# A change to a kernel

A Trainium2 kernel in Tile for eight cores. Each change is traced through the code before it is run; then its result is given, and at the end why.

## The inputs

From the reference program:

~~~python
kernel_name = 'mk_seq_postln_d1_jaxref_r4_5dc73c'
_drawn_inputs = setup_float32
def setup_float32(seed: int=0):
    np.random.seed(seed)
    _w = jnp.asarray
    def _L0_attn_setup():
        import jax, jax.numpy as jnp
        import numpy as np
        B, L, D = (8, 1024, 256)
        key = jax.random.key(0)
        k1, k2, k3, k4, k5 = jax.random.split(key, 5)
        s = 1.0 / np.sqrt(D)
        return {'x': jax.random.normal(k1, (B, L, D), dtype=jnp.float32), 'Wg': jax.random.uniform(k2, (1, D), dtype=jnp.float32, minval=-s, maxval=s), 'bg': jax.random.uniform(k3, (1,), dtype=jnp.float32, minval=-s, maxval=s), 'Wout': jax.random.uniform(k4, (D, D), dtype=jnp.float32, minval=-s, maxval=s), 'bout': jax.random.uniform(k5, (D,), dtype=jnp.float32, minval=-s, maxval=s)}
    _L0_attn_in = _L0_attn_setup()
    def _L0_ffn_setup():
        import jax, jax.numpy as jnp
        import numpy as np
        DIM = 256
        def _reference_tuple_inner(x, W_r, W_k, W_v, mu_r, mu_k):
            B, T, C = x.shape
            x_prev = jnp.concatenate([jnp.zeros((B, 1, C), x.dtype), x[:, :-1, :]], axis=1)
            xr = mu_r * x + (1.0 - mu_r) * x_prev
            xk = mu_k * x + (1.0 - mu_k) * x_prev
            r = jax.nn.sigmoid(jnp.einsum('btc,dc->btd', xr, W_r))
            k = jnp.einsum('btc,dc->btd', xk, W_k)
            k_act = jnp.square(jax.nn.relu(k))
            out = r * jnp.einsum('btc,dc->btd', k_act, W_v)
            new_state = x[:, -1, :]
            return (out, new_state)
        key = jax.random.key(0)
        ks = jax.random.split(key, 6)
        B, T, C = (8, 512, DIM)
        x = jax.random.normal(ks[0], (B, T, C), dtype=jnp.float32)
        s = 1.0 / np.sqrt(C)
        W_r = jax.random.uniform(ks[1], (C, C), jnp.float32, -s, s)
        W_k = jax.random.uniform(ks[2], (C, C), jnp.float32, -s, s)
        W_v = jax.random.uniform(ks[3], (C, C), jnp.float32, -s, s)
        mu_r = jax.random.uniform(ks[4], (C,), jnp.float32)
        mu_k = jax.random.uniform(ks[5], (C,), jnp.float32)
        return {'x': x, 'W_r': W_r, 'W_k': W_k, 'W_v': W_v, 'mu_r': mu_r, 'mu_k': mu_k}
    _L0_ffn_in = _L0_ffn_setup()
    _d = {'L0_attn_x': _L0_attn_in['x'], 'L0_attn_Wg': _L0_attn_in['Wg'], 'L0_attn_bg': _L0_attn_in['bg'], 'L0_attn_Wout': _L0_attn_in['Wout'], 'L0_attn_bout': _L0_attn_in['bout'], 'L0_ffn_W_r': _L0_ffn_in['W_r'], 'L0_ffn_W_k': _L0_ffn_in['W_k'], 'L0_ffn_W_v': _L0_ffn_in['W_v'], 'L0_ffn_mu_r': _L0_ffn_in['mu_r'], 'L0_ffn_mu_k': _L0_ffn_in['mu_k']}
    _x0 = _d['L0_attn_x']
    _d['L0_attn_x'] = jax.random.normal(jax.random.fold_in(jax.random.key(0), 1), (2, 2048, 256), dtype=_x0.dtype)
    del _x0
    return _d
def setup_float32(seed=0):
    import zlib
    import numpy as np
    out = dict(_drawn_inputs(seed))
    spreads = {}
    factors = {'L0_ffn_W_r': 3.084, 'L0_ffn_mu_r': 6.452}
    for name, (base, spread) in spreads.items():
        noise = np.random.default_rng([zlib.crc32(name.encode()), seed]).standard_normal(out[name].shape)
        drawn = base * np.exp(spread * noise) if base else spread * noise
        out[name] = jnp.asarray(drawn.astype(out[name].dtype))
    for name, factor in factors.items():
        out[name] = (out[name] * factor).astype(out[name].dtype)
    return out
def setup_inputs():
    return {k: jnp.asarray(v).astype(jnp.bfloat16) for k, v in setup_float32(0).items()}
~~~

## The kernel

This version passes the check below.

~~~python
from contextlib import ExitStack
from concourse import bass, mybir
from concourse.libnrt import (
    PhysicalAddress,
    get_dma_mask_from_physical,
    logical_to_physical_core_id,
)
from concourse.masks import make_identity
BF = mybir.dt.bfloat16
F32 = mybir.dt.float32
ACT = mybir.ActivationFunctionType
OP = mybir.AluOpType
POOL = mybir.EngineType.Pool
SP = mybir.EngineType.SP
NODE = 128
P = 128
T = 512
C = 256
NT = 4
EPS = 1e-5
N_WARM = 4
def input_shard_spec():
    return {"L0_attn_x": ("core_a", ("core_b", "hbm"), None)}
def _phys(node_id_4):
    return [logical_to_physical_core_id(lg, node_id_4, trn_type="TRN2") for lg in range(NODE)]
def _mask(src, dst, taken, n):
    free = get_dma_mask_from_physical(src, dst) & ~taken
    es = [e for e in range(16) if free >> e & 1][:n]
    assert len(es) == n
    return sum(1 << e for e in es)
def kernel(tc, ins, outs):
    nc = tc.nc
    x = ins["L0_attn_x"]
    out = outs[0]
    n_arms = NODE if _phys(0) == _phys(1) else 4 * NODE
    H = T // 2
    with ExitStack() as es:
        cst = es.enter_context(tc.sbuf_pool(name="cst", bufs=1))
        sb = es.enter_context(tc.sbuf_pool(name="sb", bufs=1))
        wk = es.enter_context(tc.sbuf_pool(name="wk", bufs=3))
        psy = es.enter_context(tc.psum_pool(name="psy", bufs=1))
        ps = es.enter_context(tc.psum_pool(name="ps", bufs=5))
        es.enter_context(
            tc.manual_schedule(
                engines={
                    mybir.EngineType.PE,
                    mybir.EngineType.Activation,
                    mybir.EngineType.DVE,
                    mybir.EngineType.Pool,
                }
            )
        )
        def bank(shape, dt, name):
            return ps.tile(shape, dt, name=name, tag="ps")
        rcvE = sb.tile([3, C], BF, name="rcvE")
        rcvP = sb.tile([3, 2], F32, name="rcvP")
        rcvX = sb.tile([1, C], BF, name="rcvX")
        dumE = sb.tile([1, 3, C], BF, name="dumE")
        dumP = sb.tile([3, 2], F32, name="dumP")
        dumX = sb.tile([1, C], BF, name="dumX")
        gat = [sb.tile([P, 8, C], BF, name=f"gat{j}") for j in range(NT)]
        o = [sb.tile([P, C], BF, name=f"o{j}") for j in range(NT)]
        xn = sb.tile([P, NT, C], BF, name="xn")
        xv = x[0].rearrange("(j p) c -> p j c", p=P)
        for i in range(2):
            nc.sync.dma_start(out=xn[:, 2 * i : 2 * i + 2, :], in_=xv[:, 2 * i : 2 * i + 2, :])
        wg = cst.tile([P, 2], BF, name="wg")
        bg = cst.tile([P, 1], BF, name="bg")
        wnat = {}
        mus = {}
        def load_w(k):
            w = cst.tile([P, 2, C], BF, name="n_" + k)
            nc.sync.dma_start(out=w[:], in_=ins[k].rearrange("(h p) c -> p h c", p=P))
            wnat[k] = w
        def load_mu(k):
            m = cst.tile([P, 2], BF, name="b_" + k)
            nc.sync.dma_start(out=m[:], in_=ins[k].rearrange("(h p) -> p h", p=P))
            mus[k] = m
        load_w("L0_attn_Wout")
        load_w("L0_ffn_W_k")
        bout = cst.tile([1, C], BF, name="bout")
        nc.sync.dma_start(out=bout[:], in_=ins["L0_attn_bout"][None, :])
        load_mu("L0_ffn_mu_k")
        load_mu("L0_ffn_mu_r")
        load_w("L0_ffn_W_r")
        load_w("L0_ffn_W_v")
        warm = cst.tile([P, T], BF, name="warm")
        nc.vector.memset(warm[:], 0.0)
        scr = cst.tile([P, 1], F32, name="scr")
        nc.scalar.activation(scr[:], warm[:, 0:1], ACT.Sigmoid)
        nc.gpsimd.dma_start(out=wg[:], in_=ins["L0_attn_Wg"][0].rearrange("(h p) -> p h", p=P))
        nc.gpsimd.dma_start(out=bg[:], in_=ins["L0_attn_bg"][None, :].broadcast_to([P, 1]))
        imp = cst.tile([P, H], BF, name="imp")
        nc.vector.memset(imp[:, P:H], 0.0)
        make_identity(nc, imp[:, 0:P])
        ident = imp[:, 0:P]
        nc.vector.memset(rcvE[:], 0.0)
        nc.vector.memset(rcvP[:], 1.0)
        nc.vector.memset(rcvX[:], 0.0)
        ones = cst.tile([1, P], BF, name="ones")
        nc.vector.memset(ones[:], 1.0)
        mhalf = cst.tile([P, 1], F32, name="mhalf")
        nc.vector.memset(mhalf[:], -0.5)
        wps = psy.tile([P, T], F32, name="wps")
        def warm_pe(n, w=T):
            for _ in range(n):
                nc.tensor.matmul(wps[:, 0:w], warm[:, 0:P], warm[:, 0:w], start=True, stop=True)
        warm_pe(N_WARM)
        with tc.collective(
            replica_groups=[list(range(8))],
            shared_outs=[t[:] for t in (rcvE, rcvP, rcvX, dumE, dumP, dumX, *gat)],
            sems=3 + NT,
        ) as cc:
            semE, semP, semX = cc.sems[0:3]
            semG = cc.sems[3:]
            def arms(engines):
                for arm in tc.SwitchCoreId(engines, n=n_arms):
                    phys = _phys(arm.node_id_4 & 1)
                    r = arm.logical % 8
                    yield phys, arm.logical - r, r
            def send(phys, src, dst, out_ap, in_ap, sem, mask):
                pa = PhysicalAddress.from_phys(phys[dst])
                cc.remote_dma(out_ap, in_ap, remote_sem=sem, pid=pa.pnc, routing_id=pa.rid, dma_engine_mask=mask)
            xT = sb.tile([P, 2, T], BF, name="xT")
            def x_transpose(t):
                pt = bank([P, 2, H], BF, f"pt{t}")
                for h in range(2):
                    for i in range(2):
                        nc.tensor.transpose(
                            pt[:, h, i * P : (i + 1) * P], xn[:, 2 * t + i, h * P : (h + 1) * P], ident
                        )
                return pt
            def x_evac(t, pt):
                nc.scalar.copy(xT[:, 0, t * H : (t + 1) * H], pt[:, 0, :])
                nc.vector.tensor_copy(xT[:, 1, t * H : (t + 1) * H], pt[:, 1, :])
            wgb = cst.tile([P, 2, P], BF, name="wgb")
            fbg = cst.tile([P, 2], F32, name="fbg")
            for h in range(2):
                nc.gpsimd.tensor_copy(wgb[:, h, :], wg[:, h : h + 1].broadcast_to([P, P]))
            nc.gpsimd.tensor_copy(fbg[:, 0:1], bg[:])
            nc.gpsimd.tensor_scalar(fbg[:, 1:2], bg[:], -1.0, None, OP.mult)
            pt0 = x_transpose(0)
            x_evac(0, pt0)
            pt1 = x_transpose(1)
            x_evac(1, pt1)
            def w_transpose(k):
                pt = bank([P, 2, C], BF, "wpt")
                for i in range(2):
                    for q in range(2):
                        nc.tensor.transpose(pt[:, i, q * P : (q + 1) * P], wnat[k][:, q, i * P : (i + 1) * P], ident)
                return pt
            zp = []
            def gate_mm(t):
                z = bank([P, H], F32, f"z{t}")
                for h in range(2):
                    nc.tensor.matmul(z[:], wgb[:, h, :], xT[:, h, t * H : (t + 1) * H], start=h == 0, stop=h == 1)
                zp.append(z)
            a = sb.tile([P, T], F32, name="a")
            def gate_act(t):
                nc.scalar.activation(a[:, t * H : (t + 1) * H], zp[t][:], ACT.Sigmoid, bias=fbg[:, 1:2], scale=-1.0)
            gate_mm(0)
            gate_act(0)
            wop = w_transpose("L0_attn_Wout")
            woT = cst.tile([P, 2, C], BF, name="woT")
            nc.vector.tensor_copy(woT[:], wop[:])
            gate_mm(1)
            zc = bank([P, NT], F32, "zc")
            for j in range(NT):
                for h in range(2):
                    nc.tensor.matmul(
                        zc[:, j : j + 1], xT[:, h, j * P : (j + 1) * P], wg[:, h : h + 1], start=h == 0, stop=h == 1
                    )
            gate_act(1)
            g = sb.tile([P, NT], F32, name="g")
            nc.scalar.activation(g[:], zc[:], ACT.Sigmoid, bias=fbg[:, 0:1])
            A = [sb.tile([P, H if j % 2 == 0 else P], BF, name=f"A{j}") for j in range(NT)]
            def decay(j):
                lo = j * P
                n = A[j].shape[1]
                nc.vector.tensor_tensor_scan(A[j][:], a[:, lo : lo + n], imp[:, 0:n], 0.0, OP.mult, OP.add)
            for j in range(NT):
                decay(j)
            yb = [psy.tile([P, 2, C], F32, name=f"y{i}") for i in range(2)]
            y = [yb[j // 2][:, j % 2, :] for j in range(NT)]
            def acc(j, lhsT, rhs, start=False):
                nc.tensor.matmul(y[j], lhsT, rhs, start=start, stop=True, skip_group_check=True)
            def dec(i, j):
                off = (j - i) * P
                return A[i][:, off : off + P]
            for j in range(NT):
                acc(j, ident, xn[:, j, :], start=j % 2 == 0)
            xw = sb.tile([P, NT, C], BF, name="xw")
            xps = []
            for i in range(2):
                xp = bank([P, 2, C], F32, "xp")
                for u in range(2):
                    j = 2 * i + u
                    for h in range(2):
                        nc.tensor.matmul(xp[:, u, :], xT[:, h, j * P : (j + 1) * P], woT[:, h, :], start=h == 0, stop=h == 1)
                    xps.append(xp[:, u, :])
                for u in range(2):
                    j = 2 * i + u
                    nc.scalar.mul(xw[:, j, :], xps[j], g[:, j : j + 1])
            sc = sb.tile([1, 2, 3], BF, name="sc")
            nc.gpsimd.tensor_copy(sc[:, 0, :], a[0:1, 0:1].broadcast_to([1, 3]))
            pa = sb.tile([1, 1], F32, name="pa")
            nc.gpsimd.tensor_tensor(pa[:], a[0:1, 0:1], a[0:1, H : H + 1], OP.mult)
            nc.gpsimd.tensor_tensor(
                sc[:, 1, :], pa[:].broadcast_to([1, 3]), A[0][0:1, H - 1 : H].broadcast_to([1, 3]), OP.mult
            )
            for j in range(NT):
                acc(j, ones[:], bout[:])
            wkp = w_transpose("L0_ffn_W_k")
            ewA = bank([1, C], F32, "ewA")
            nc.tensor.matmul(ewA[:], A[0][:, H - 1 : H], xw[:, 0, :], start=True, stop=False)
            nc.tensor.matmul(ewA[:], A[1][:, P - 1 : P], xw[:, 1, :], start=False, stop=True)
            payA = sb.tile([1, C], BF, name="payA")
            nc.vector.tensor_scalar(payA[:], ewA[:], a[0:1, H : H + 1], None, OP.mult)
            for j in (0, 1):
                for i in range(0, j + 1):
                    acc(j, dec(i, j), xw[:, i, :])
            bc = bank([3, T], F32, "bc")
            nc.tensor.matmul(bc[:, 0:H], sc[:, 0, :], A[0][0:1, :], start=True, stop=True)
            nc.tensor.matmul(bc[:, H:T], sc[:, 1, :], A[2][0:1, :], start=True, stop=True)
            pp = sb.tile([3, 1], F32, name="pp")
            nc.vector.tensor_copy(pp[:], bc[:, T - 1 : T])
            ew = bank([1, C], F32, "ew")
            nc.tensor.matmul(ew[:], A[2][:, H - 1 : H], xw[:, 2, :], start=True, stop=False)
            nc.tensor.matmul(ew[:], A[3][:, P - 1 : P], xw[:, 3, :], start=False, stop=False)
            nc.tensor.matmul(ew[:], A[2][0:1, H - 1 : H], payA[:], start=False, stop=True)
            payE = sb.tile([1, C], BF, name="payE")
            nc.scalar.copy(payE[:], ew[:])
            for j in (2, 3):
                acc(j, A[2][0:1, (j - 2) * P : (j - 1) * P], payA[:])
            for phys, base, r in arms([POOL]):
                s, me = r % 4, base + r
                b4 = base + r - s
                taken = 0
                for d in (1, 2):
                    dst = b4 + (s + d) % 4
                    m = _mask(phys[me], phys[dst], taken, 1)
                    taken |= m
                    tgt = rcvP if s + d < 4 else dumP
                    if d == 1:
                        send(phys, me, dst, tgt[1:3, 0:1], pp[0:2, :], semP, m)
                    else:
                        send(phys, me, dst, tgt[2:3, 1:2], pp[0:1, :], semP, m)
                for d in (1, 2, 3):
                    dst = b4 + (s + d) % 4
                    m = _mask(phys[me], phys[dst], taken, 1)
                    taken |= m
                    tgt = rcvE[d - 1 : d, :] if s + d < 4 else dumE[0:1, d - 1, :]
                    send(phys, me, dst, tgt, payE[:], semE, m)
            for j in (2, 3):
                for i in range(2, j + 1):
                    acc(j, dec(i, j), xw[:, i, :])
            wrp = w_transpose("L0_ffn_W_r")
            m12 = {}
            for mk in ("L0_ffn_mu_k", "L0_ffn_mu_r"):
                mc = cst.tile([P, 2], F32, name="mc_" + mk)
                md = cst.tile([P, 2], F32, name="md_" + mk)
                nc.gpsimd.tensor_copy(mc[:], mus[mk][:])
                nc.gpsimd.tensor_scalar(md[:], mc[:], -1.0, 1.0, OP.mult, OP.add)
                m12[mk] = (mc, md)
            wk1 = cst.tile([P, 2, C], BF, name="wk1")
            wk2 = cst.tile([P, 2, C], BF, name="wk2")
            wr1 = cst.tile([P, 2, C], BF, name="wr1")
            wr2 = cst.tile([P, 2, C], BF, name="wr2")
            wvT = cst.tile([P, 2, C], BF, name="wvT")
            for m, w in enumerate((wk1, wk2)):
                for i in range(2):
                    nc.vector.tensor_scalar(w[:, i, :], wkp[:, i, :], m12["L0_ffn_mu_k"][m][:, i : i + 1], None, OP.mult)
            for m, w in enumerate((wr1, wr2)):
                for i in range(2):
                    nc.scalar.mul(w[:, i, :], wrp[:, i, :], m12["L0_ffn_mu_r"][m][:, i : i + 1])
            wvp = w_transpose("L0_ffn_W_v")
            nc.scalar.copy(wvT[:], wvp[:])
            cc.wait_inc(semP, 2, acquire=[rcvP[:], dumP[:]])
            cAc = sb.tile([3, T], BF, name="cAc")
            nc.vector.tensor_scalar(cAc[:], bc[:], rcvP[:, 0:1], rcvP[:, 1:2], OP.mult, OP.mult)
            cc.wait_inc(semE, 3, acquire=[rcvE[:], dumE[:]])
            warm_pe(2)
            L = (0, 1, 3, 2)
            for j in L:
                acc(j, cAc[:, j * P : (j + 1) * P], rcvE[:])
            warm_pe(4)
            def stats(src):
                st = wk.tile([P, 6], F32, name="st")
                mv = wk.tile([P, 2], F32, name="mv")
                nc.vector.bn_stats(st[:], src)
                nc.vector.bn_aggr(mv[:], st[:])
                rs = wk.tile([P, 1], F32, name="rs")
                nc.vector.tensor_scalar(rs[:], mv[:, 1:2], EPS, None, OP.add)
                rq = wk.tile([P, 1], F32, name="rq")
                nc.gpsimd.tensor_tensor(rq[:], rs[:], mhalf[:], OP.pow)
                return mv, rq
            x1 = sb.tile([P, NT, C], BF, name="x1")
            x1T = sb.tile([P, 2, T + 2], BF, name="x1T")
            st1 = {}
            def bn1(j):
                st1[j] = stats(y[j])
            def norm1(j):
                mv, rs = st1[j]
                nm = wk.tile([P, 1], F32, name="nm")
                nc.vector.tensor_scalar(nm[:], mv[:, 0:1], rs[:], -1.0, OP.mult, OP.mult)
                nc.scalar.activation(x1[:, j, :], y[j], ACT.Identity, bias=nm[:], scale=rs[:])
            def tr1(j):
                pt = bank([P, 2, P], BF, "x1pt")
                for h in range(2):
                    nc.tensor.transpose(pt[:, h, :], x1[:, j, h * P : (h + 1) * P], ident)
                nc.scalar.copy(x1T[:, :, 2 + j * P : 2 + (j + 1) * P], pt[:])
            def send_x():
                for phys, base, r in arms([POOL]):
                    s, me = r % 4, base + r
                    dst = base + r - s + (s + 1) % 4
                    tgt = rcvX if s < 3 else dumX
                    send(phys, me, dst, tgt[:], x1[P - 1 : P, 3, :], semX, _mask(phys[me], phys[dst], 0, 1))
            def halo():
                cc.wait_inc(semX, 1, acquire=[rcvX[:], dumX[:]])
                hp = bank([P, 2], F32, "hp")
                for h in range(2):
                    nc.tensor.matmul(hp[:, h : h + 1], rcvX[:, h * P : (h + 1) * P], ones[:, 0:1], start=True, stop=True)
                nc.scalar.copy(x1T[:, :, 1:2], hp[:])
            kps, rps, kas, rgs, vps, st2, y2s = {}, {}, {}, {}, {}, {}, {}
            def mm_k(j):
                cur = [x1T[:, h, 2 + j * P : 2 + (j + 1) * P] for h in range(2)]
                prv = [x1T[:, h, 1 + j * P : 1 + (j + 1) * P] for h in range(2)]
                kp = bank([P, 2, P], F32, "kp")
                for q in range(2):
                    n = 0
                    for w, s_ in ((wk1, cur), (wk2, prv)):
                        for h in range(2):
                            nc.tensor.matmul(kp[:, q, :], w[:, h, q * P : (q + 1) * P], s_[h], start=n == 0, stop=n == 3)
                            n += 1
                rp = bank([P, C], F32, "rp")
                n = 0
                for w, s_ in ((wr1, cur), (wr2, prv)):
                    for h in range(2):
                        nc.tensor.matmul(rp[:], s_[h], w[:, h, :], start=n == 0, stop=n == 3)
                        n += 1
                kps[j], rps[j] = kp, rp
            def act_k(j):
                kr = wk.tile([P, 2, P], BF, name="kr")
                ka = wk.tile([P, 2, P], BF, name="ka")
                nc.scalar.activation(kr[:], kps[j][:], ACT.Relu)
                nc.scalar.activation(ka[:], kr[:], ACT.Square)
                rg = wk.tile([P, C], F32, name="rg")
                nc.scalar.activation(rg[:], rps[j][:], ACT.Sigmoid)
                kas[j], rgs[j] = ka, rg
            def mm_v(j):
                vp = bank([P, C], F32, "vp")
                for q in range(2):
                    nc.tensor.matmul(vp[:], kas[j][:, q, :], wvT[:, q, :], start=q == 0, stop=q == 1)
                vps[j] = vp
            def dve_y(j):
                rv = wk.tile([P, C], BF, name="rv")
                nc.vector.tensor_tensor(rv[:], vps[j][:], rgs[j][:], OP.mult)
                y2 = wk.tile([P, C], BF, name="y2")
                nc.vector.tensor_tensor(y2[:], rv[:], x1[:, j, :], OP.add)
                y2s[j] = y2
                st2[j] = stats(y2[:])
            def norm2(j):
                mv, rs = st2[j]
                nc.vector.tensor_scalar(o[j][:], y2s[j][:], mv[:, 0:1], rs[:], OP.subtract, OP.mult)
                for phys, base, r in arms([POOL]):
                    me = base + r
                    if r:
                        send(
                            phys, me, base, gat[j][:, r, :], o[j][:], semG[j],
                            get_dma_mask_from_physical(phys[me], phys[base]),
                        )
            bn1(0)
            bn1(1)
            norm1(0)
            tr1(0)
            bn1(3)
            norm1(1)
            tr1(1)
            bn1(2)
            norm1(3)
            mm_k(1)
            send_x()
            act_k(1)
            tr1(3)
            norm1(2)
            mm_v(1)
            tr1(2)
            dve_y(1)
            mm_k(2)
            act_k(2)
            norm2(1)
            mm_k(3)
            mm_v(2)
            dve_y(2)
            act_k(3)
            halo()
            norm2(2)
            mm_k(0)
            mm_v(3)
            dve_y(3)
            act_k(0)
            norm2(3)
            mm_v(0)
            dve_y(0)
            norm2(0)
            outv = out.rearrange("b (s j p) c -> j p (b s) c", s=4, j=NT, p=P)
            for phys, base, r in arms([POOL, SP]):
                if r == 0:
                    total = sum(get_dma_mask_from_physical(phys[base + q], phys[base]).bit_count() for q in range(1, 8))
                    for j in (1, 2, 3, 0):
                        nc.sync.dma_start(out=outv[j, :, 0, :], in_=o[j][:])
                        cc.wait_inc(semG[j], total, acquire=[gat[j][:]])
                        nc.sync.dma_start(out=outv[j, :, 1:8, :], in_=gat[j][:, 1:8, :])
~~~

## The check

Each version is built for the chip and then run in the instruction-level simulator with its race detector on. The run must end, and the outputs must be finite and agree with the reference within bounds. A version can fail by a data race, a semaphore race, a deadlock, NaN or inf, wrong values, a read of memory that it has not written, or a refusal by the build. The simulator fills memory that was never written with NaN and refuses most reads of bytes that still belong to an earlier tile. Tile gives a tile its slot at its first write; tiles of one tag take their slots in the order in which the code first writes them, while other ready work may be reordered; a deadlock over slots is found when the kernel is built.

## Change 1, to the kernel above

~~~diff
--- before.py
+++ after.py
@@ -39,7 +39,7 @@
         sb = es.enter_context(tc.sbuf_pool(name="sb", bufs=1))
         wk = es.enter_context(tc.sbuf_pool(name="wk", bufs=3))
         psy = es.enter_context(tc.psum_pool(name="psy", bufs=1))
-        ps = es.enter_context(tc.psum_pool(name="ps", bufs=5))
+        ps = es.enter_context(tc.psum_pool(name="ps", bufs=3))
         es.enter_context(
             tc.manual_schedule(
                 engines={
@@ -50,8 +50,10 @@
                 }
             )
         )
-        def bank(shape, dt, name):
-            return ps.tile(shape, dt, name=name, tag="ps")
+        def bank(shape, dt, name, at="r"):
+            if at == "r":
+                return ps.tile(shape, dt, name=name, tag="r")
+            return psy.tile(shape, dt, name=name, tag=at)
         rcvE = sb.tile([3, C], BF, name="rcvE")
         rcvP = sb.tile([3, 2], F32, name="rcvP")
         rcvX = sb.tile([1, C], BF, name="rcvX")
@@ -101,11 +103,11 @@
         nc.vector.memset(ones[:], 1.0)
         mhalf = cst.tile([P, 1], F32, name="mhalf")
         nc.vector.memset(mhalf[:], -0.5)
-        wps = psy.tile([P, T], F32, name="wps")
-        def warm_pe(n, w=T):
+        wps = bank([P, T], F32, "wps", "w")
+        def warm_pe(t, n, w=T):
             for _ in range(n):
-                nc.tensor.matmul(wps[:, 0:w], warm[:, 0:P], warm[:, 0:w], start=True, stop=True)
-        warm_pe(N_WARM)
+                nc.tensor.matmul(t[:, 0:w], warm[:, 0:P], warm[:, 0:w], start=True, stop=True)
+        warm_pe(wps, N_WARM)
         with tc.collective(
             replica_groups=[list(range(8))],
             shared_outs=[t[:] for t in (rcvE, rcvP, rcvX, dumE, dumP, dumX, *gat)],
@@ -122,85 +124,63 @@
                 pa = PhysicalAddress.from_phys(phys[dst])
                 cc.remote_dma(out_ap, in_ap, remote_sem=sem, pid=pa.pnc, routing_id=pa.rid, dma_engine_mask=mask)
             xT = sb.tile([P, 2, T], BF, name="xT")
-            def x_transpose(t):
-                pt = bank([P, 2, H], BF, f"pt{t}")
-                for h in range(2):
-                    for i in range(2):
-                        nc.tensor.transpose(
-                            pt[:, h, i * P : (i + 1) * P], xn[:, 2 * t + i, h * P : (h + 1) * P], ident
-                        )
-                return pt
-            def x_evac(t, pt):
-                nc.scalar.copy(xT[:, 0, t * H : (t + 1) * H], pt[:, 0, :])
-                nc.vector.tensor_copy(xT[:, 1, t * H : (t + 1) * H], pt[:, 1, :])
             wgb = cst.tile([P, 2, P], BF, name="wgb")
             fbg = cst.tile([P, 2], F32, name="fbg")
             for h in range(2):
                 nc.gpsimd.tensor_copy(wgb[:, h, :], wg[:, h : h + 1].broadcast_to([P, P]))
+            nc.gpsimd.tensor_scalar(fbg[:, 1:2], bg[:], -1.0, None, OP.mult)
             nc.gpsimd.tensor_copy(fbg[:, 0:1], bg[:])
-            nc.gpsimd.tensor_scalar(fbg[:, 1:2], bg[:], -1.0, None, OP.mult)
-            pt0 = x_transpose(0)
-            x_evac(0, pt0)
-            pt1 = x_transpose(1)
-            x_evac(1, pt1)
-            def w_transpose(k):
-                pt = bank([P, 2, C], BF, "wpt")
+            for t in range(2):
+                for h in range(2):
+                    pt = bank([P, H], BF, f"pt{t}{h}", f"y{2 * t + h}")
+                    for i in range(2):
+                        nc.tensor.transpose(pt[:, i * P : (i + 1) * P], xn[:, 2 * t + i, h * P : (h + 1) * P], ident)
+                    cp = nc.scalar.copy if h == 0 else nc.vector.tensor_copy
+                    cp(xT[:, h, t * H : (t + 1) * H], pt[:])
+            def w_transpose(k, at="r"):
+                pt = bank([P, 2, C], BF, "wpt" + k, at)
                 for i in range(2):
                     for q in range(2):
                         nc.tensor.transpose(pt[:, i, q * P : (q + 1) * P], wnat[k][:, q, i * P : (i + 1) * P], ident)
                 return pt
-            zp = []
-            def gate_mm(t):
-                z = bank([P, H], F32, f"z{t}")
-                for h in range(2):
-                    nc.tensor.matmul(z[:], wgb[:, h, :], xT[:, h, t * H : (t + 1) * H], start=h == 0, stop=h == 1)
-                zp.append(z)
-            a = sb.tile([P, T], F32, name="a")
-            def gate_act(t):
-                nc.scalar.activation(a[:, t * H : (t + 1) * H], zp[t][:], ACT.Sigmoid, bias=fbg[:, 1:2], scale=-1.0)
-            gate_mm(0)
-            gate_act(0)
             wop = w_transpose("L0_attn_Wout")
             woT = cst.tile([P, 2, C], BF, name="woT")
             nc.vector.tensor_copy(woT[:], wop[:])
-            gate_mm(1)
-            zc = bank([P, NT], F32, "zc")
+            a = sb.tile([P, T], F32, name="a")
+            for t in range(2):
+                z = bank([P, H], F32, f"z{t}")
+                for h in range(2):
+                    nc.tensor.matmul(z[:], wgb[:, h, :], xT[:, h, t * H : (t + 1) * H], start=h == 0, stop=h == 1)
+                nc.scalar.activation(a[:, t * H : (t + 1) * H], z[:], ACT.Sigmoid, bias=fbg[:, 1:2], scale=-1.0)
+            zc = bank([P, NT], F32, "zc", "w")
             for j in range(NT):
                 for h in range(2):
                     nc.tensor.matmul(
                         zc[:, j : j + 1], xT[:, h, j * P : (j + 1) * P], wg[:, h : h + 1], start=h == 0, stop=h == 1
                     )
-            gate_act(1)
             g = sb.tile([P, NT], F32, name="g")
             nc.scalar.activation(g[:], zc[:], ACT.Sigmoid, bias=fbg[:, 0:1])
             A = [sb.tile([P, H if j % 2 == 0 else P], BF, name=f"A{j}") for j in range(NT)]
-            def decay(j):
+            for j in range(NT):
                 lo = j * P
                 n = A[j].shape[1]
                 nc.vector.tensor_tensor_scan(A[j][:], a[:, lo : lo + n], imp[:, 0:n], 0.0, OP.mult, OP.add)
+            xw = sb.tile([P, NT, C], BF, name="xw")
             for j in range(NT):
-                decay(j)
-            yb = [psy.tile([P, 2, C], F32, name=f"y{i}") for i in range(2)]
-            y = [yb[j // 2][:, j % 2, :] for j in range(NT)]
+                xp = bank([P, C], F32, f"xp{j}", "r" if j < 3 else "w")
+                for h in range(2):
+                    nc.tensor.matmul(xp[:], xT[:, h, j * P : (j + 1) * P], woT[:, h, :], start=h == 0, stop=h == 1)
+                nc.scalar.mul(xw[:, j, :], xp[:], g[:, j : j + 1])
+            y = [bank([P, C], F32, f"y{j}", f"y{j}") for j in range(NT)]
             def acc(j, lhsT, rhs, start=False):
-                nc.tensor.matmul(y[j], lhsT, rhs, start=start, stop=True, skip_group_check=True)
+                nc.tensor.matmul(y[j][:], lhsT, rhs, start=start, stop=True, skip_group_check=True)
             def dec(i, j):
                 off = (j - i) * P
                 return A[i][:, off : off + P]
             for j in range(NT):
-                acc(j, ident, xn[:, j, :], start=j % 2 == 0)
-            xw = sb.tile([P, NT, C], BF, name="xw")
-            xps = []
-            for i in range(2):
-                xp = bank([P, 2, C], F32, "xp")
-                for u in range(2):
-                    j = 2 * i + u
-                    for h in range(2):
-                        nc.tensor.matmul(xp[:, u, :], xT[:, h, j * P : (j + 1) * P], woT[:, h, :], start=h == 0, stop=h == 1)
-                    xps.append(xp[:, u, :])
-                for u in range(2):
-                    j = 2 * i + u
-                    nc.scalar.mul(xw[:, j, :], xps[j], g[:, j : j + 1])
+                acc(j, ident, xn[:, j, :], start=True)
+            for j in range(NT):
+                acc(j, ones[:], bout[:])
             sc = sb.tile([1, 2, 3], BF, name="sc")
             nc.gpsimd.tensor_copy(sc[:, 0, :], a[0:1, 0:1].broadcast_to([1, 3]))
             pa = sb.tile([1, 1], F32, name="pa")
@@ -208,19 +188,23 @@
             nc.gpsimd.tensor_tensor(
                 sc[:, 1, :], pa[:].broadcast_to([1, 3]), A[0][0:1, H - 1 : H].broadcast_to([1, 3]), OP.mult
             )
-            for j in range(NT):
-                acc(j, ones[:], bout[:])
-            wkp = w_transpose("L0_ffn_W_k")
+            m12 = {}
+            for mk in ("L0_ffn_mu_k", "L0_ffn_mu_r"):
+                mc = cst.tile([P, 2], F32, name="mc_" + mk)
+                md = cst.tile([P, 2], F32, name="md_" + mk)
+                nc.gpsimd.tensor_copy(mc[:], mus[mk][:])
+                nc.gpsimd.tensor_scalar(md[:], mc[:], -1.0, 1.0, OP.mult, OP.add)
+                m12[mk] = (mc, md)
             ewA = bank([1, C], F32, "ewA")
             nc.tensor.matmul(ewA[:], A[0][:, H - 1 : H], xw[:, 0, :], start=True, stop=False)
             nc.tensor.matmul(ewA[:], A[1][:, P - 1 : P], xw[:, 1, :], start=False, stop=True)
             payA = sb.tile([1, C], BF, name="payA")
             nc.vector.tensor_scalar(payA[:], ewA[:], a[0:1, H : H + 1], None, OP.mult)
+            bc = bank([3, T], F32, "bc")
+            nc.tensor.matmul(bc[:, 0:H], sc[:, 0, :], A[0][0:1, :], start=True, stop=True)
             for j in (0, 1):
                 for i in range(0, j + 1):
                     acc(j, dec(i, j), xw[:, i, :])
-            bc = bank([3, T], F32, "bc")
-            nc.tensor.matmul(bc[:, 0:H], sc[:, 0, :], A[0][0:1, :], start=True, stop=True)
             nc.tensor.matmul(bc[:, H:T], sc[:, 1, :], A[2][0:1, :], start=True, stop=True)
             pp = sb.tile([3, 1], F32, name="pp")
             nc.vector.tensor_copy(pp[:], bc[:, T - 1 : T])
@@ -230,8 +214,6 @@
             nc.tensor.matmul(ew[:], A[2][0:1, H - 1 : H], payA[:], start=False, stop=True)
             payE = sb.tile([1, C], BF, name="payE")
             nc.scalar.copy(payE[:], ew[:])
-            for j in (2, 3):
-                acc(j, A[2][0:1, (j - 2) * P : (j - 1) * P], payA[:])
             for phys, base, r in arms([POOL]):
                 s, me = r % 4, base + r
                 b4 = base + r - s
@@ -252,58 +234,62 @@
                     tgt = rcvE[d - 1 : d, :] if s + d < 4 else dumE[0:1, d - 1, :]
                     send(phys, me, dst, tgt, payE[:], semE, m)
             for j in (2, 3):
+                acc(j, A[2][0:1, (j - 2) * P : (j - 1) * P], payA[:])
+            for j in (2, 3):
                 for i in range(2, j + 1):
                     acc(j, dec(i, j), xw[:, i, :])
+            wkp = w_transpose("L0_ffn_W_k", "w")
             wrp = w_transpose("L0_ffn_W_r")
-            m12 = {}
-            for mk in ("L0_ffn_mu_k", "L0_ffn_mu_r"):
-                mc = cst.tile([P, 2], F32, name="mc_" + mk)
-                md = cst.tile([P, 2], F32, name="md_" + mk)
-                nc.gpsimd.tensor_copy(mc[:], mus[mk][:])
-                nc.gpsimd.tensor_scalar(md[:], mc[:], -1.0, 1.0, OP.mult, OP.add)
-                m12[mk] = (mc, md)
+            wvp = w_transpose("L0_ffn_W_v")
             wk1 = cst.tile([P, 2, C], BF, name="wk1")
             wk2 = cst.tile([P, 2, C], BF, name="wk2")
             wr1 = cst.tile([P, 2, C], BF, name="wr1")
             wr2 = cst.tile([P, 2, C], BF, name="wr2")
             wvT = cst.tile([P, 2, C], BF, name="wvT")
-            for m, w in enumerate((wk1, wk2)):
-                for i in range(2):
-                    nc.vector.tensor_scalar(w[:, i, :], wkp[:, i, :], m12["L0_ffn_mu_k"][m][:, i : i + 1], None, OP.mult)
+            def evac_k(m, i):
+                w = (wk1, wk2)[m]
+                nc.vector.tensor_scalar(w[:, i, :], wkp[:, i, :], m12["L0_ffn_mu_k"][m][:, i : i + 1], None, OP.mult)
+            evac_k(0, 0)
+            evac_k(0, 1)
             for m, w in enumerate((wr1, wr2)):
                 for i in range(2):
                     nc.scalar.mul(w[:, i, :], wrp[:, i, :], m12["L0_ffn_mu_r"][m][:, i : i + 1])
-            wvp = w_transpose("L0_ffn_W_v")
             nc.scalar.copy(wvT[:], wvp[:])
             cc.wait_inc(semP, 2, acquire=[rcvP[:], dumP[:]])
             cAc = sb.tile([3, T], BF, name="cAc")
             nc.vector.tensor_scalar(cAc[:], bc[:], rcvP[:, 0:1], rcvP[:, 1:2], OP.mult, OP.mult)
+            evac_k(1, 0)
+            evac_k(1, 1)
             cc.wait_inc(semE, 3, acquire=[rcvE[:], dumE[:]])
-            warm_pe(2)
             L = (0, 1, 3, 2)
             for j in L:
                 acc(j, cAc[:, j * P : (j + 1) * P], rcvE[:])
-            warm_pe(4)
-            def stats(src):
+            wps2 = bank([P, T], F32, "wps2", "w")
+            warm_pe(wps2, 9)
+            def stat_a(src):
                 st = wk.tile([P, 6], F32, name="st")
+                nc.vector.bn_stats(st[:], src)
+                return st
+            def stat_b(st):
                 mv = wk.tile([P, 2], F32, name="mv")
-                nc.vector.bn_stats(st[:], src)
+                rs = wk.tile([P, 1], F32, name="rs")
                 nc.vector.bn_aggr(mv[:], st[:])
-                rs = wk.tile([P, 1], F32, name="rs")
-                nc.vector.tensor_scalar(rs[:], mv[:, 1:2], EPS, None, OP.add)
-                rq = wk.tile([P, 1], F32, name="rq")
-                nc.gpsimd.tensor_tensor(rq[:], rs[:], mhalf[:], OP.pow)
-                return mv, rq
+                ve = wk.tile([P, 1], F32, name="ve")
+                nc.gpsimd.tensor_scalar(ve[:], mv[:, 1:2], EPS, None, OP.add)
+                nc.gpsimd.tensor_tensor(rs[:], ve[:], mhalf[:], OP.pow)
+                return mv, rs
             x1 = sb.tile([P, NT, C], BF, name="x1")
             x1T = sb.tile([P, 2, T + 2], BF, name="x1T")
+            sa = {}
             st1 = {}
-            def bn1(j):
-                st1[j] = stats(y[j])
+            for j, k in ((0, None), (1, 0), (3, 1), (2, 3)):
+                sa[j] = stat_a(y[j][:])
+                if k is not None:
+                    st1[k] = stat_b(sa[k])
+            st1[2] = stat_b(sa[2])
             def norm1(j):
                 mv, rs = st1[j]
-                nm = wk.tile([P, 1], F32, name="nm")
-                nc.vector.tensor_scalar(nm[:], mv[:, 0:1], rs[:], -1.0, OP.mult, OP.mult)
-                nc.scalar.activation(x1[:, j, :], y[j], ACT.Identity, bias=nm[:], scale=rs[:])
+                nc.vector.tensor_scalar(x1[:, j, :], y[j][:], mv[:, 0:1], rs[:], OP.subtract, OP.mult)
             def tr1(j):
                 pt = bank([P, 2, P], BF, "x1pt")
                 for h in range(2):
@@ -322,33 +308,34 @@
                     nc.tensor.matmul(hp[:, h : h + 1], rcvX[:, h * P : (h + 1) * P], ones[:, 0:1], start=True, stop=True)
                 nc.scalar.copy(x1T[:, :, 1:2], hp[:])
             kps, rps, kas, rgs, vps, st2, y2s = {}, {}, {}, {}, {}, {}, {}
-            def mm_k(j):
-                cur = [x1T[:, h, 2 + j * P : 2 + (j + 1) * P] for h in range(2)]
-                prv = [x1T[:, h, 1 + j * P : 1 + (j + 1) * P] for h in range(2)]
-                kp = bank([P, 2, P], F32, "kp")
-                for q in range(2):
-                    n = 0
-                    for w, s_ in ((wk1, cur), (wk2, prv)):
+            where = {0: ("y0", "y1"), 1: ("y3", "y2"), 2: ("r", "r"), 3: ("y3", "y2")}
+            def mm_k(j, parts=(0, 1)):
+                srcs = [[x1T[:, h, 2 - p + j * P : 2 - p + (j + 1) * P] for h in range(2)] for p in range(2)]
+                if 0 in parts:
+                    kps[j] = bank([P, 2, P], F32, "kp", where[j][0])
+                    rps[j] = bank([P, C], F32, "rp", where[j][1])
+                def mm(out_, lhsT, rhs, first):
+                    nc.tensor.matmul(out_, lhsT, rhs, start=first, stop=True, skip_group_check=True)
+                for p in parts:
+                    for q in range(2):
                         for h in range(2):
-                            nc.tensor.matmul(kp[:, q, :], w[:, h, q * P : (q + 1) * P], s_[h], start=n == 0, stop=n == 3)
-                            n += 1
-                rp = bank([P, C], F32, "rp")
-                n = 0
-                for w, s_ in ((wr1, cur), (wr2, prv)):
+                            w = (wk1, wk2)[p]
+                            mm(kps[j][:, q, :], w[:, h, q * P : (q + 1) * P], srcs[p][h], p == 0 and q == 0 and h == 0)
+                for p in parts:
                     for h in range(2):
-                        nc.tensor.matmul(rp[:], s_[h], w[:, h, :], start=n == 0, stop=n == 3)
-                        n += 1
-                kps[j], rps[j] = kp, rp
+                        mm(rps[j][:], srcs[p][h], (wr1, wr2)[p][:, h, :], p == 0 and h == 0)
             def act_k(j):
                 kr = wk.tile([P, 2, P], BF, name="kr")
                 ka = wk.tile([P, 2, P], BF, name="ka")
                 nc.scalar.activation(kr[:], kps[j][:], ACT.Relu)
                 nc.scalar.activation(ka[:], kr[:], ACT.Square)
+                kas[j] = ka
+            def act_r(j):
                 rg = wk.tile([P, C], F32, name="rg")
                 nc.scalar.activation(rg[:], rps[j][:], ACT.Sigmoid)
-                kas[j], rgs[j] = ka, rg
+                rgs[j] = rg
             def mm_v(j):
-                vp = bank([P, C], F32, "vp")
+                vp = bank([P, C], F32, "vp", "w")
                 for q in range(2):
                     nc.tensor.matmul(vp[:], kas[j][:, q, :], wvT[:, q, :], start=q == 0, stop=q == 1)
                 vps[j] = vp
@@ -358,10 +345,11 @@
                 y2 = wk.tile([P, C], BF, name="y2")
                 nc.vector.tensor_tensor(y2[:], rv[:], x1[:, j, :], OP.add)
                 y2s[j] = y2
-                st2[j] = stats(y2[:])
-            def norm2(j):
+                st2[j] = stat_b(stat_a(y2[:]))
+            def norm2(j, eng):
                 mv, rs = st2[j]
-                nc.vector.tensor_scalar(o[j][:], y2s[j][:], mv[:, 0:1], rs[:], OP.subtract, OP.mult)
+                eng.tensor_scalar(o[j][:], y2s[j][:], mv[:, 0:1], rs[:], OP.subtract, OP.mult)
+            def send_o(j):
                 for phys, base, r in arms([POOL]):
                     me = base + r
                     if r:
@@ -369,40 +357,45 @@
                             phys, me, base, gat[j][:, r, :], o[j][:], semG[j],
                             get_dma_mask_from_physical(phys[me], phys[base]),
                         )
-            bn1(0)
-            bn1(1)
             norm1(0)
             tr1(0)
-            bn1(3)
             norm1(1)
             tr1(1)
-            bn1(2)
             norm1(3)
-            mm_k(1)
             send_x()
-            act_k(1)
+            mm_k(0, (0,))
             tr1(3)
             norm1(2)
+            mm_k(1)
+            tr1(2)
+            act_k(1)
+            act_r(1)
+            mm_k(2)
             mm_v(1)
-            tr1(2)
+            act_k(2)
+            act_r(2)
             dve_y(1)
-            mm_k(2)
-            act_k(2)
-            norm2(1)
             mm_k(3)
             mm_v(2)
+            halo()
+            norm2(1, nc.vector)
+            send_o(1)
+            act_k(3)
+            act_r(3)
             dve_y(2)
-            act_k(3)
-            halo()
-            norm2(2)
-            mm_k(0)
+            mm_k(0, (1,))
             mm_v(3)
+            act_k(0)
+            act_r(0)
+            norm2(2, nc.vector)
+            send_o(2)
             dve_y(3)
-            act_k(0)
-            norm2(3)
             mm_v(0)
+            norm2(3, nc.vector)
+            send_o(3)
             dve_y(0)
-            norm2(0)
+            norm2(0, nc.vector)
+            send_o(0)
             outv = out.rearrange("b (s j p) c -> j p (b s) c", s=4, j=NT, p=P)
             for phys, base, r in arms([POOL, SP]):
                 if r == 0:
~~~

### Trace

1. Hunks in diff order.
 - `ps` goes from 5 slots to 3, tag "r"; `bank(..., at)` puts other tiles in `psy` (bufs=1) under tags "w", "y0".."y3".
 - `wps` moves to tag "w"; `warm_pe` takes a tile.
 - x transposes use four `[P, H]` BF tiles on y0..y3, evacuated by ACT (h=0) and DVE (h=1).
 - Gates: `z` on "r", `zc` on "w". `xp0..2` on "r", `xp3` on "w".
 - `y` becomes four `[P, C]` F32 tiles, each with `start=True`.
 - `m12` moves earlier; the payA `acc` pair moves after the sends; `wkp` on "w"; `evac_k` splits around `cAc`; warm-up becomes `wps2`, 9 matmuls.
 - `stats` splits into `stat_a`/`stat_b`; all four first-norm statistics run before any `norm1`; `norm1` moves to DVE.
 - `mm_k` gains `parts` and `where`; `act_r`, `send_o` split off; the final order changes.

2. PSUM space: "r" takes 3 banks, and "w", y0, y1, y2, y3 take 5. That is 8 of 8 banks. The largest tile is `[P, T]` F32 = 2048 bytes, one bank. It fits exactly.

3. Tag "w" order: wps, zc, xp3, wkp, wps2, vp1, vp2, vp3, vp0. `zc` is read by the `g` activation before the `xp3` matmul needs the slot, and that activation depends on nothing later. `wkp` follows `nc.scalar.mul(xw[:, 3, :])`. `wps2` needs `evac_k(1, 1)`, which sits behind `cAc` on DVE; `cAc` waits for peers' `semP`, sent earlier from `pp`. Nothing there depends on `wps2`. vp2 waits for dve_y(1)'s `rv`, behind `norm1` work only. This chain closes.

4. Tag "r" order: wop, z0, z1, xp0, xp1, xp2, ewA, bc, ew, wrp, wvp, four x1pt, kp2, rp2, hp. `xp0` needs the `woT` copy; ewA needs xw0's mul; wrp needs payA. Could `wvp` stall for `bc`, which lives until `cAc`? Even if it gets that slot, `cAc` needs `bc`, `rcvP` and the earlier `evac_k(0, *)`, none after `wvp`. `hp` finds x1pt2's slot free, or waits for act_k(2)/act_r(2), which precede the halo copy on ACT. No cycle.

5. Tags y0..y3: each `y[j]` follows the evacuation of its `pt`. `mm_k(0, (0,))` overwrites y0 and y1 after `norm1(0)` and `norm1(1)`; `mm_k(1)` takes y3 and y2 after `norm1(3)` and `norm1(2)`. `mm_k(3)` needs act_k(1) and act_r(1), which are earlier on ACT. All releases lie ahead of their claimants.

6. Written bits in `mm_k`: only p=0, q=0, h=0 starts. The Trainium skill's PSUM page says that a starting matmul clears the bits of the whole 2 KiB bank over the quadrants written. So the first q=1 matmul (columns 128..255) overwrites and later ones add. Each tile has its own bank. For j=0, part 1 comes later with no start and adds onto part 0 in y0/y1, which nothing else claims between. The values are right. `2 - p` gives cur columns 2..129 and prv columns 1..128 for j=0; column 1 is written by `halo()` before `mm_k(0, (1,))`.

7. Algebra: `norm1` as (y - mean) * rs equals the old scale-and-bias form. `acc(j, ident, xn[:, j, :], start=True)` clears four separate banks. The new Pool add of EPS reads `mv`, an SBUF tile, which Pool may access. `m12` uses `mus`, loaded earlier.

8. The `wk` pool: `wk = ... bufs=3`, unchanged, with tiles under shared names "st", "mv", "rs", "ve". The statistics loop by hand on DVE, whose order is written by hand because DVE is listed in `tc.manual_schedule`:
 - trip (0, None): bn_stats st0.
 - trip (1, 0): bn_stats st1; `stat_b(sa[0])`: bn_aggr mv0, Pool writes ve0, rs0.
 - trip (3, 1): bn_stats st3; bn_aggr mv1; Pool rs1.
 - trip (2, 3): bn_stats st2, the fourth `st`, with st0 freed by bn_aggr mv0; then bn_aggr mv3; Pool rs3.
 - after the loop: `st1[2] = stat_b(sa[2])`: bn_aggr mv2, the fourth `mv`.

9. Does mv2 have a slot? The three slots hold mv0, mv1, mv3. mv0's last reader is `norm1(0)`: `nc.vector.tensor_scalar(x1[:, j, :], y[j][:], mv[:, 0:1], rs[:], ...)`. The calls come after `st1[2] = stat_b(sa[2])`; `norm1(0)` is the first of the final list. So on DVE, bn_aggr of mv2 waits for the release of mv0, whose reader `norm1(0)` stands behind it in the same DVE stream. Neither can go. mv1 and mv3 are also last read by later `norm1` calls, so no other slot frees.

10. Does the same hold for `rs`? Pool's fourth `rs` write waits for `norm1(0)` too, a second claimant held up by the knot, though `norm1(0)` does not stand behind it; `ve` is freed by its own pow. Was this present before? Earlier `bn1(0)`, `bn1(1)`, `norm1(0)`, `bn1(3)`, `norm1(1)`, `bn1(2)` put the fourth `mv` after `norm1(0)`, with at most three live. The hoist created the cycle.

11. Could reordering rescue it? It would have to lift `norm1(0)` above bn_aggr mv2 on DVE, an engine placed under manual scheduling; the printed lines give no sign that this is allowed.

12. Second norm: `st2` runs 1, 2, 3, 0, with norm2(1) ahead of dve_y(2), so at most two `mv` are live. `y2` is likewise freed by `norm2`. Remote counts for semP, semE, semX and semG are unchanged.

13. Ranking: PSUM tags, written bits and semaphores close. The fourth `mv` needs a fourth slot while the release of mv0 lies behind it on DVE, in this written order. The forecast is a slot deadlock, found at the build.

Verdict before the run: it deadlocks (chance of passing: 8 in 100).

### Result

The version deadlocked.

~~~text
concourse.bass_interp.DeadlockException: Deadlock detected!
Tile mv_2931 (needed by I-2933, InstBNStatsAggregate from kernel.py::276) is waiting for a slot of tag 'mv' (without tag= or offset=, a tile's tag is its name) of pool 'wk' (bufs=3); all of that tag's slots are held by mv_2909, mv_2917, mv_2925.
If the tiles on a line above must be live at the same time, raise bufs= for their tag or give some of them another tag.
Core 0, ins I-2935, InstTensorScalarPtr from kernel.py::278 deadlocked waiting for instruction I-2933, InstBNStatsAggregate from kernel.py::276 to complete in instruction I-2935
Core 0, ins I-2936, InstTensorTensor from kernel.py::279 deadlocked waiting for instruction I-2935, InstTensorScalarPtr from kernel.py::278 to complete in instruction I-2936
Core 0, ins I-2937, InstTensorScalarPtr from kernel.py::292 deadlocked waiting for instruction I-2933, InstBNStatsAggregate from kernel.py::276 to start in instruction I-2937
Core 0, ins I-2939, InstMatmult from kernel.py::296 deadlocked waiting for instruction I-2937, InstTensorScalarPtr from kernel.py::292 to complete in instruction I-2939
Core 0, ins I-2940, InstMatmult from kernel.py::296 deadlocked waiting for instruction I-2937, InstTensorScalarPtr from kernel.py::292 to complete in instruction I-2940
Core 0, ins I-2940, InstMatmult from kernel.py::296 deadlocked waiting for instruction I-2939, InstMatmult from kernel.py::296 to start in instruction I-2940
Core 0, ins I-2941, InstTensorCopy from kernel.py::297 deadlocked waiting for instruction I-2939, InstMatmult from kernel.py::296 to complete in instruction I-2941
Core 0, ins I-2941, InstTensorCopy from kernel.py::297 deadlocked waiting for instruction I-2940, InstMatmult from kernel.py::296 to complete in instruction I-2941
Core 0, ins I-2942, InstTensorScalarPtr from kernel.py::292 deadlocked waiting for instruction I-2937, InstTensorScalarPtr from kernel.py::292 to start in instruction I-2942
Core 0, ins I-2944, InstMatmult from kernels/til
~~~

## Trying a fix

Steps 9 and 10 found this fault. `mv_2931`, needed by I-2933, is mv2; `mv_2909`, `mv_2917` and `mv_2925` are mv0, mv1 and mv3, and I-2937 is `norm1(0)`. Four `mv` must live together, so `wk` needs `bufs=4`, which keeps the hoist.

~~~diff
--- before.py
+++ after.py
@@ -38,5 +38,5 @@
         cst = es.enter_context(tc.sbuf_pool(name="cst", bufs=1))
         sb = es.enter_context(tc.sbuf_pool(name="sb", bufs=1))
-        wk = es.enter_context(tc.sbuf_pool(name="wk", bufs=3))
+        wk = es.enter_context(tc.sbuf_pool(name="wk", bufs=4))
         psy = es.enter_context(tc.psum_pool(name="psy", bufs=1))
         ps = es.enter_context(tc.psum_pool(name="ps", bufs=3))
~~~

Four slots hold all four first-norm `mv` and `rs`; the fifth of each comes in `dve_y(1)`, behind every `norm1` on DVE. The extra slot of `kr`, `ka`, `rg`, `rv`, `y2` and the small tiles costs under 4 KiB per partition of SBUF, and PSUM stays at eight banks. The remaining risk is a fault hidden behind this one, in the PSUM tags or the ungrouped `mm_k` accumulation; both recount cleanly, so a pass is likely. Chance of passing: 88 in 100.

The patched version passed the check.

The run confirms that four slots close the knot and that no second fault shows in the check; the patched version was not run on a chip. It cures the fault and keeps the hoist. It gives up SBUF for a fourth slot of every `wk` tag, though `mv` alone needs it. A separate pool for `mv`, or `norm1(0)` written before `st1[2] = stat_b(sa[2])`, would be other places to mend. No run tested those.

## Why change 1 failed

The rule comes from the message and the code: a tile without a tag has its name as its own tag, `bufs` counts slots per tag, and a slot is freed only after the tile's last use, which for `mv` is its read in `norm1`.

The earlier kernel had the same `bufs=3` and was protected by its order: `norm1(0)` preceded `bn1(3)`, and `norm1(1)` preceded `bn1(2)`, so at most two `mv` were live.

On a chip. The build stops while the instructions are being ordered, so no program exists and nothing reaches a chip.

The trace in hindsight. The forecast was right, by the real cause. Steps 8 and 9 decided it.

Step 11 rested partly on the scheduler's unseen behaviour. The result settles it: the message has `norm1(0)` waiting for the fourth `bn_aggr` to start, so it was not lifted.

Step 10 named `rs` as a second claimant. The message names only `mv` as waiting for a slot, and shows the `pow` waiting for the EPS add, so an `rs` wait by itself was not run. The patched version does not have it, since the fourth slot covers `rs` too.

The patched version also bears out, in the check, the closures of steps 3 to 6 on PSUM tags and written bits.

To carry over. When a change hoists producers of a rotating tile above its consumers on an engine under manual scheduling, count the tiles of that tag live at each producer against `bufs`. Where the count exceeds `bufs`, check whether the use that frees a slot stands behind that producer, later on the same engine or through a chain of waits over other engines.
